# A change to a kernel

A Trainium2 kernel in Tile. Each change is traced through the code before it is run; then its result is given, and at the end why.

## The inputs

From the reference program:

~~~python
kernel_name = 'mk_gnn_preln_d1_gnn_r8_06bf6d'
_drawn_inputs = setup_inputs
def setup_inputs(seed: int=0):
    np.random.seed(seed)
    _w = jnp.asarray
    def _rec_inputs():
        import jax
        import jax.numpy as jnp
        _gk = jax.random.key(seed)
        x = -0.0003713 + 1 * jax.random.normal(jax.random.fold_in(_gk, 1), (12500, 256), jnp.float32)
        _s = jax.random.randint(jax.random.fold_in(_gk, 2), (100000,), 0, 12500, jnp.int32)
        _d = jax.random.randint(jax.random.fold_in(_gk, 3), (100000,), 0, 12500, jnp.int32)
        _loop = jnp.arange(12500, dtype=jnp.int32)
        src = jnp.concatenate([_s, _d, _loop])
        dst = jnp.concatenate([_d, _s, _loop])
        _o = jnp.argsort(dst, stable=True)
        src = src[_o]
        dst = dst[_o]
        edge_type_8 = jax.random.randint(jax.random.fold_in(_gk, 12), (212500,), 0, 8, jnp.int32)
        return (x, src, dst, edge_type_8)
    x, src, dst, edge_type_8 = _rec_inputs()
    def _L0_gnn_setup():
        import jax, jax.numpy as jnp
        import numpy as np
        N_NODES = 6250
        N_EDGES = 100000
        IN_FEAT = 256
        OUT_FEAT = 256
        NUM_RELS = 8
        ALPHA = 0.5
        key = jax.random.key(seed)
        k1, k2, k3, k4, k5, k6 = jax.random.split(key, 6)
        x = jax.random.normal(k1, (N_NODES, IN_FEAT), dtype=jnp.float32)
        edge_index = jax.random.randint(k2, (2, N_EDGES), 0, N_NODES, dtype=jnp.int64)
        edge_type = jax.random.randint(k3, (N_EDGES,), 0, NUM_RELS, dtype=jnp.int64)
        gain = float(np.sqrt(2.0))
        lim_w = gain * float(np.sqrt(6.0 / (IN_FEAT + OUT_FEAT)))
        weight = jax.random.uniform(k4, (NUM_RELS, IN_FEAT, OUT_FEAT), dtype=jnp.float32, minval=-lim_w, maxval=lim_w)
        loop_weight = jax.random.uniform(k5, (IN_FEAT, OUT_FEAT), dtype=jnp.float32, minval=-lim_w, maxval=lim_w)
        h_bias = jnp.zeros((OUT_FEAT,), dtype=jnp.float32)
        return {'edge_index': edge_index, 'x': x, 'edge_type': edge_type, 'weight': weight, 'h_bias': h_bias, 'loop_weight': loop_weight}
    _L0_gnn_all = _L0_gnn_setup()
    _L0_gnn_in = {k: v for k, v in _L0_gnn_all.items() if k in ('weight', 'h_bias', 'loop_weight')}
    del _L0_gnn_all
    return {'x': x, 'src': src, 'dst': dst, 'edge_type_8': edge_type_8, 'L0_gnn_weight': _L0_gnn_in['weight'], 'L0_gnn_h_bias': _L0_gnn_in['h_bias'], 'L0_gnn_loop_weight': _L0_gnn_in['loop_weight']}
def setup_inputs(seed=0):
    import zlib
    import numpy as np
    out = dict(_drawn_inputs(seed))
    spreads = {'L0_gnn_h_bias': (0.0, 0.31)}
    factors = {}
    for name, (base, spread) in spreads.items():
        noise = np.random.default_rng([zlib.crc32(name.encode()), seed]).standard_normal(out[name].shape)
        drawn = base * np.exp(spread * noise) if base else spread * noise
        out[name] = jnp.asarray(drawn.astype(out[name].dtype))
    for name, factor in factors.items():
        out[name] = (out[name] * factor).astype(out[name].dtype)
    return out
~~~

## The kernel

This version passes the check below. Parts that the changes do not touch are left out, as marked.

~~~python
import dataclasses
from contextlib import ExitStack
import concourse.bass as bass
import concourse.tile as tile
from concourse import mybir
from concourse.masks import make_identity, make_lower_triangular
from concourse._compat import with_exitstack
F32 = mybir.dt.float32
BF16 = mybir.dt.bfloat16
U8 = mybir.dt.uint8
I32 = mybir.dt.int32
AF = mybir.ActivationFunctionType
ALU = mybir.AluOpType
AX = mybir.AxisListType
PSUM = bass.MemoryType.PSUM
DRAM = bass.MemoryType.DRAM
SYNC_DEP = mybir.DependencyInfo(mybir.DependencyClass.Sync, mybir.DependencyReason.DATA)
DVE = mybir.EngineType.DVE
SP = mybir.EngineType.SP
ACT = mybir.EngineType.Activation
P = 128
EPS = 1e-5
# ... lines 23 to 29 stand in the diff
SHIFT = 7
LASTS = 22
PLACES = 32
TURNS = 256
NEAR = 8
WIN = 22
TAPER = 1
REACH = ((0, 13), (5, 17))
GROUP = 128
SLOTS = 6
CLEARED = 3
RING = GROUP * SLOTS
# ... lines 42 to 49 left out
CLOSE = 8
# ... lines 51 to 62 left out
PAIR = 2
# ... lines 64 to 69 left out
BATCH = 4
# ... lines 71 to 80 left out
ROOM = 5
SHARE = 1.15
OVERDUE = 24
REGS = 16
class Plan:
    def __init__(self, N, E):
        U = PAIR * P
        first = RAW * U
        self.parts = []
        if E > first:
            size = int((P * U - SPARE) * E / (E - N))
# ... lines 92 to 98 stand in the diff
        self.NT = NU * PAIR - (1 if self.EU <= P else 0)
        a = size / P if E > first else EDGES
        self.rate = N / E * a
# ... lines 102 to 108 stand in the diff
        self.starts = [0, *range(rest, N, GROUP)] if rest else list(range(0, N, GROUP))
        self.ends = self.starts[1:] + [N]
        self.NG = len(self.starts)
        self.last = [
            min([NU - 1, *(int((e + 2 - b) / a) + (g < self.NG - SOON) for a, b in self.low)])
            for g, e in enumerate(self.ends)]
        self.last[-1] = NU - 1
        self.first = [
            max(0, min(int((s - WIN - 2 - b) / a) for a, b in self.high) - 1) if s else 0
            for s in self.starts]
        self.blocks = [
            [k for k in range(1, NB)
# ... lines 121 to 128 stand in the diff
    E = src.shape[0]
    KC = D // P
    R = w.shape[2] // D
    with tc.tile_pool(name="gd", bufs=1, space=DRAM) as gd, \
            tc.tile_pool(name="gc", bufs=1) as gc, \
            tc.tile_pool(name="gs", bufs=1) as gs, \
            tc.tile_pool(name="gp", bufs=1, space=PSUM) as gp:
        hx = gd.tile([N * R, D], F32, name="hx")
        acc = gd.tile([N + P, D], F32, name="gacc")
        before = gc.tile([P, P], F32, name="before")
        make_lower_triangular(nc, before, val=1.0, diag=False)
        spare = gc.tile([P, 1], F32, name="spare")
        nc.gpsimd.iota(spare, pattern=[[0, 1]], base=N, channel_multiplier=1,
# ... lines 142 to 145 left out
        def at(a, start, n):
            return a[start : start + n] if isinstance(start, int) else a[bass.ds(start, n)]
        def nodes(d0, n):
            hr = gs.tile([P, D], F32, name="g_hr")
            nc.sync.dma_start(hr[:n], at(h32, d0, n))
            xr = gs.tile([P, D], F32, name="g_xr")
            nc.sync.dma_start(xr[:n], at(x, d0, n))
# ... lines 153 to 162 left out
            nc.sync.dma_start(at(acc, d0, n), xr[:n])
# ... lines 164 to 171 left out
            nc.sync.dma_start(
                at(hx.rearrange("(n r) d -> n r d", r=R), d0, n), hs[:n])
        def edges(e0, n):
            column = [[1, n], [1, 1]]
            c = {}
            for name, a in (("s", src), ("d", dst), ("t", etype)):
                i = gs.tile([P, 1], I32, name=f"g_{name}")
                nc.sync.dma_start(i[:n], at(a, e0, n).rearrange("(p q) -> p q", q=1))
# ... lines 180 to 182 left out
            nc.sync.dma_start(row[:n, :n], at(dst, e0, n).unsqueeze(0).to_broadcast([n, n]))
# ... lines 184 to 191 left out
            nc.vector.tensor_sub(away[:n], spare[:n], c["d"][:n])
# ... lines 193 to 209 left out
        for body, total in ((nodes, N), (edges, E)):
# ... lines 211 to 215 left out
        nc.sync.dma_start(out, acc[:N])
# ... lines 217 to 228 left out
):
    nc = tc.nc
    N, D = x.shape
    E = src.shape[0]
    R = weight.shape[0]
# ... lines 234 to 236 left out
    assert all(o + n <= WIN for o, n in REACH)
    assert KC * R * WIN <= 512
    plan = Plan(N, E)
    NT = plan.NT
    U = PAIR * P
    NU = plan.NU
    EU = plan.EU
    NB = plan.NB
    TB, SB = (R - 1).bit_length(), SHIFT
    assert R == 1 << TB and N << (TB + SB) < 1 << 24
    assert RAW <= P and RAW % REGS == 0 and WIDE - U < 1 << SB and BEFORE + EDGES < WIDE and PAIR * BEFORE <= WIDE - U
# ... lines 248 to 250 left out
    h32 = dram.tile([N, D], F32, name="h32")
    h32_bytes = h32.bitcast(U8).rearrange("n d -> (n d)").unsqueeze(0)
    const = ctx.enter_context(tc.tile_pool(name="const", bufs=1))
# ... lines 254 to 258 left out
    low = const.tile([P, NB], F32, name="low")
    high = const.tile([P, NB], F32, name="high")
    counts = const.tile([P, NB], F32, name="counts")
    line = const.tile([P, XG * GROUP], F32, name="line")
# ... lines 263 to 268 left out
    own = const.tile([P, 2], F32, name="own")
# ... lines 270 to 272 left out
    NK = -(-(N + plan.skew) // RING)
    wraps = const.tile([P, NK], F32, name="wraps")
    def row_of(u):
        return (0, u) if u < RAW else (1 + (u - RAW) // P, (u - RAW) % P)
    NARROWED = max(0, (row_of(NU - 1)[1] + 1 - TAPER) // PAIR * PAIR)
# ... lines 278 to 285 left out
    with ExitStack() as main:
# ... lines 287 to 292 left out
        small = main.enter_context(tc.tile_pool(name="small", bufs=4))
# ... lines 294 to 296 left out
        marks = main.enter_context(tc.tile_pool(name="marks", bufs=1))
        selves = main.enter_context(tc.tile_pool(name="selves", bufs=SLOTS + 1))
        types = main.enter_context(tc.tile_pool(name="types", bufs=2))
        ps_e = main.enter_context(tc.tile_pool(name="ps_e", bufs=1, space=PSUM))
        banks = [ps_e.tile([P, 512], F32, name=f"ps{i}") for i in range(BANKS)]
        ps_c = main.enter_context(tc.tile_pool(name="ps_c", bufs=1, space=PSUM))
        fixed = ps_c.tile([P, 512], F32, name="fixed")
        iota_f = fixed[:, :C]
        packed = fixed[:, C : C + WIDE].bitcast(I32)
        assert C + WIDE <= 512
        ps_d = main.enter_context(tc.tile_pool(name="ps_d", bufs=1, space=PSUM))
        pt = ps_d.tile([P, 512], F32, name="pt")
        ps_o = main.enter_context(tc.tile_pool(name="ps_o", bufs=1, space=PSUM))
# ... lines 310 to 316 stand in the diff
        landings = [tc.alloc_semaphore(f"landed{i}") for i in range(LANDINGS)]
        landed = {}
        state = {"h32": None}
        runs = {}
        def in_run(kind, i, last):
            name, count = runs.get(kind, (None, 0))
            key = f"{kind}{count}"
            if last:
                if name is not None:
                    tc.declare_fence(i.ins, group=key)
                runs[kind] = (None, count + 1)
# ... lines 328 to 335 left out
        def fill_in(b):
            nat = filled_in[b] = natural()
            nat["spans"] = small.tile([P, 2], I32, name="spans")
            if b == NB - 1:
                rows_ = plan.parts[b - 1][2]
                for name in "std":
                    nc.vector.memset(nat[name][(rows_ - 1) // 64 * 64 :], N if name == "d" else 0)
                nc.vector.memset(nat["spans"][:, 1:2], N)
        def load_indices(b):
# ... lines 345 to 347 left out
            if b == 0:
                for name, a in (("s", src), ("d", dst), ("t", etype)):
                    nc.sync.dma_start(nat[name][:, :U], bass.AP(
                        tensor=a.tensor, offset=a.offset, ap=[[U, P], [1, U]]))
                return nat
            start, stop, rows_ = plan.parts[b - 1]
            half = rows_ // 2
            tail = b == NB - 1
            back = stop - (rows_ - half) * EDGES - BEFORE
            for name, a, more in (("s", src, 0), ("d", dst, 1), ("t", etype, 0)):
                for r, n, begin in ((0, half, start - BEFORE), (half, rows_ - half - tail, back)):
                    nc.sync.dma_start(nat[name][r : r + n, : WIDE + more], bass.AP(
                        tensor=a.tensor, offset=a.offset + begin, ap=[[EDGES, n], [1, WIDE + more]]))
                if tail:
                    begin = stop - EDGES - BEFORE
                    nc.sync.dma_start(
                        nat[name][rows_ - 1 : rows_, : E - begin],
                        a[begin:E].rearrange("(p q) -> p q", p=1))
# ... lines 366 to 370 left out
        def turned(got, cols, to):
# ... lines 372 to 376 left out
            return [lambda: shared(
                turn, [(2, lambda: nc.vector.tensor_copy(to(), pt[:, :U]))], wait=SETTLE)]
        def work_tile(got, name, tag, dtype=F32):
            got[name] = ep.tile(
                [P, U if tag == 3 else WIDE], dtype, tag=f"work{tag}", name=name)
            return got[name]
        def core(got, name):
            return got[name][:, BEFORE : BEFORE + EDGES]
# ... lines 385 to 390 left out
        def compacted(got, bit, bits, n):
            def step(k):
# ... lines 393 to 397 left out
            return [lambda k=k: step(k) for k in range(bits)]
        def sources(b, got):
            if b == 0:
                def copy():
                    nc.vector.tensor_copy(work_tile(got, "sf", 2)[:, :U], got["s"][:, :U])
                return [copy, *turned(
                    got, "sf", lambda: gidx.setdefault(b, idx.tile([P, U], I32, name="gidx")))]
# ... lines 405 to 407 left out
            def layout():
                start, stop, n = plan.parts[b - 1]
# ... lines 410 to 413 left out
                nc.vector.tensor_scalar(
                    steps[:, v], rank, float(EDGES - U), float(-BEFORE), op0=ALU.mult, op1=ALU.add)
                nc.vector.scalar_tensor_tensor(
                    steps[:, v], later[:, v], float((U - EDGES) * n), steps[:, v],
                    op0=ALU.mult, op1=ALU.add)
                nc.vector.tensor_scalar(
                    own[:, v], rank, float(half - 1), float(stop - start - n * EDGES),
                    op0=ALU.is_equal, op1=ALU.mult)
                nc.vector.tensor_scalar(own[:, v], own[:, v], float(EDGES), None, op0=ALU.add)
                if n < P:
                    beyond = small.tile([P, 1], F32, name="beyond")
                    nc.vector.tensor_scalar(
                        beyond, rank, float(n), float(-EDGES - 1), op0=ALU.is_ge, op1=ALU.mult)
                    nc.vector.tensor_tensor(own[:, v], own[:, v], beyond, op=ALU.add)
            def spans():
                start, stop, n = plan.parts[b - 1]
# ... lines 430 to 438 left out
                nc.vector.tensor_scalar(
                    got["again"], apart, float(n * U - (stop - start)), middle[:, v],
# ... lines 441 to 457 left out
            def unpacks():
                nc.vector.tensor_single_scalar(
                    work_tile(got, "from", 5, I32)[:, :U], packed[:, :U], TB + SB,
                    op=ALU.logical_shift_right)
                nc.vector.tensor_scalar(
                    work_tile(got, "sf", 2)[:, :U], got["from"][:, :U], 0.0, float(N - 1),
                    op0=ALU.max, op1=ALU.min)
                nc.vector.tensor_single_scalar(
                    work_tile(got, "rest", 3, I32)[:, :U], packed[:, :U], (1 << (TB + SB)) - 1,
# ... lines 467 to 469 left out
            return [rises, *([layout] if fresh else []), spans, stays, shifts, codes, packs, *compacted(got, TB, SB, WIDE), unpacks,
                    *turned(got, "sf", lambda: gidx.setdefault(b, idx.tile([P, U], I32, name="gidx"))),
                    *kept_sources(b, got)]
        def last_edges(b, got):
# ... lines 474 to 477 left out
                    work_tile(got, "same", 5)[:, :EDGES], core(got, "s"), core(got, "d"),
                    op=ALU.is_equal)
            def ends():
# ... lines 481 to 483 left out
            def ours():
                got["ends"] = small.tile([P, 1], F32, name="number")
# ... lines 486 to 501 left out
                stops[b] = small.tile([P, 1], F32, name="ends")
                nc.vector.tensor_tensor(stops[b], firsts[b], got["ends"], op=ALU.add)
# ... lines 504 to 512 left out
            def begins():
                at = work_tile(got, "at", 0, I32)[:, :LASTS]
# ... lines 515 to 524 left out
        def columns(b, got):
# ... lines 526 to 528 left out
            def bases():
                if b == 0:
                    got["first"] = got["d"][:, 0:1]
                else:
# ... lines 533 to 535 left out
                    got["first"] = small.tile([P, 1], F32, name="first")
                    nc.vector.tensor_tensor(got["first"], up, got["from_"], op=ALU.add)
                got["base"] = small.tile([P, 1], F32, name="base")
                nc.vector.tensor_scalar(
                    got["base"], got["first"], low[:, b : b + 1], high[:, b : b + 1],
                    op0=ALU.max, op1=ALU.min)
            def plain():
                nc.vector.tensor_scalar(
                    work_tile(got, "col", 2)[:, :U], got["d"][:, :U], got["base"], None,
# ... lines 545 to 555 left out
            def plain_typed():
                nc.vector.scalar_tensor_tensor(
                    got["col"][:, :U], got["col"][:, :U], float(R), got["t"][:, :U],
# ... lines 559 to 564 left out
            def plain_sum():
                nc.vector.memset(counts[:, b : b + 1], 0.0)
                nc.vector.tensor_reduce(
                    counts[:RAW, b : b + 1], got["there"][:RAW, :U], AX.X, ALU.add)
            def offs():
                off = small.tile([P, 1], F32, name="off")
                nc.vector.tensor_tensor(off, got["from_"], got["base"], op=ALU.subtract)
                got["add"] = small.tile([P, PAIR], F32, name="add")
                for i, (_, o, _) in enumerate(halves):
# ... lines 574 to 577 left out
            def fits():
                fit = got["fit"] = small.tile([P, 1], F32, name="fit")
                nc.vector.scalar_tensor_tensor(
                    core(got, "stay"), line[:, :EDGES], got["own"], core(got, "stay"),
                    op0=ALU.is_lt, op1=ALU.mult, accum_out=fit)
                nc.vector.tensor_scalar(
                    fit, fit, got["ends"], got["own"], op0=ALU.add, op1=ALU.is_equal)
                far = small.tile([P, 4], F32, name="far")
                checks = [(got["again"], 0, U)]
                nc.vector.tensor_tensor(far[:, 0:1], got["first"], got["base"], op=ALU.subtract)
# ... lines 588 to 591 left out
                checks += [(far[:, i : i + 1], least, greatest) for i, least, greatest in (
                    (0, 0, WIN), (1, -NEAR, WIN), (2, 0, WIDE - U), (3, 0, WIDE - U))]
# ... lines 594 to 598 left out
            def there():
                nc.vector.tensor_scalar(
                    work_tile(got, "there", 1)[:, :U], line[:, :U], got["again"], None, op0=ALU.is_ge)
            def moved():
                work_tile(got, "col", 2)
                for i, (h, _, _) in enumerate(halves):
                    nc.vector.tensor_scalar(
                        got["col"][:, h], got["rest"][:, h], got["add"][:, i : i + 1], 0.0,
                        op0=ALU.add, op1=ALU.max)
            def to():
                for i, (h, _, n) in enumerate(halves):
# ... lines 610 to 614 left out
            def final():
                nc.vector.tensor_tensor(
                    got["col"][:, :U], got["col"][:, :U], got["there"][:, :U], op=ALU.mult)
            def valid():
                got["valid"] = small.tile([P, 1], F32, name="valid")
                nc.vector.scalar_tensor_tensor(
                    got["there"][:, :U], got["col"][:, :U], 0.0, got["there"][:, :U],
                    op0=ALU.is_gt, op1=ALU.mult, accum_out=got["valid"])
            def all_():
                nc.vector.scalar_tensor_tensor(
                    got["valid"], got["ends"], float(LASTS), got["valid"], op0=ALU.min, op1=ALU.add)
                nc.vector.tensor_tensor(
                    counts[:, b : b + 1], got["valid"], got["fit"], op=ALU.mult)
            if b == 0:
                return [
                    *kept_sources(b, got), bases, plain, plain_from, plain_to, plain_typed, plain_final, plain_sum, *turned(
                        got, "col", lambda: col.setdefault(b, cols.tile([P, U], F32, name="cols")))]
            return [bases, offs, fits, there, moved, to, final, valid, all_,
                    *turned(got, "col", lambda: col.setdefault(b, cols.tile([P, U], F32, name="cols")))]
# ... lines 634 to 653 left out
        def verdict(got):
# ... lines 655 to 659 left out
            def differs():
                nc.vector.tensor_scalar(flag, pt[0:1, 0:1], float(E), None, op0=ALU.not_equal)
# ... lines 662 to 666 left out
        done = {"norm": 0, "weights": False, "late": [], "tile": None, "free": 0, "step": False}
        def shared(first, then, ready=lambda: True, wait=0):
            if done["tile"] is None:
                first()
# ... lines 671 to 673 left out
            jobs.append((first, list(then), ready, done["tile"] + wait, done["step"]))
        def advance(t):
            if active:
                at, f, _ = active[0]
                if t is None and writes:
                    writes.pop(0)[2]()
                elif (t is None or at <= t) and not writes:
                    active.pop(0)
                    f()
                    if not active:
                        done["free"] = done["tile"] + ROOM
                return
            for k, (first, then, ready, at, of_step) in enumerate(jobs):
                if ready() and (t is None or max(at, done["free"]) <= t):
                    jobs.pop(k)
                    first()
                    active.extend((done["tile"] + d, f, of_step) for d, f in then)
                    return
        def step():
            while held():
                advance(None)
            done["step"] = True
            background.pop(0)[1]()
            done["step"] = False
        def held():
            return any(j[-1] for j in active) or any(j[-1] for j in jobs)
        def prepare(b):
# ... lines 701 to 706 stand in the diff
            k = min(XG, (N - d) // P)
            pieces += [(d, k, P)] if k else []
            if (N - d) // P < XG and (N - d) % P:
                pieces.append((d + k * P, 1, N - d - k * P))
        def rows_of(a, i):
            d, k, n = pieces[i]
            return a[d : d + k * n].rearrange("(k p) d -> p k d", p=n)
        bunch = []
        def moments(rows_, n, then, begun=None):
            if not bunch:
                bunch.append(small.tile([P, 2 * BATCH, 6], F32, name="stats") if begun is None else begun)
# ... lines 718 to 721 left out
            for row in rows_:
# ... lines 723 to 725 left out
                bunch.append(([row], n, None))
            bunch.append(([], n, then))
        def moments_by_scalar(stats, rows_, first):
            n = len(rows_)
            slots = stats[:, first : first + n, :]
            nc.vector.memset(slots, 0.0)
            for k, row in enumerate(rows_):
                nc.scalar.activation(
                    unused, row, AF.Identity, scale=1.0 / D, accum_out=slots[:, k, 1:2])
            for k, row in enumerate(rows_):
# ... lines 736 to 739 left out
        def close():
            if not bunch:
                return []
            stats, parts = bunch[0], bunch[1:]
            bunch.clear()
            rows_ = [(row, n) for r, n, _ in parts for row in r]
# ... lines 746 to 758 left out
            def after():
# ... lines 760 to 762 left out
                for j, (row, n) in enumerate(rows_):
                    nc.scalar.activation(
                        row, row, AF.Relu, bias=shift[:n, j : j + 1], scale=rstd[:n, j : j + 1])
                for _, _, then in parts:
# ... lines 767 to 770 left out
        def load_rows(i):
            if i < len(pieces):
                _, k, n = pieces[i]
                j = i % STAGED - ROWS
                if j < 0:
                    xts[i] = rowp.tile([P, XG, D], F32, tag="rows", name="xt")
                else:
                    xts[i] = w.rearrange("p c (a k d) -> p (c a) k d", k=XG, d=D)[:, j, :, :]
                nc.sync.dma_start(xts[i][:n, :k, :], rows_of(x, i))
        def norm_rows(i):
            d, k, n = pieces[i]
            xt = xts.pop(i)
            def rest():
# ... lines 784 to 786 left out
            moments([xt[:n, j, :] for j in range(k)], n, rest)
# ... lines 788 to 793 left out
        def filled(t):
            _, half, _ = place_of(t)
            return min(P, EU - half * P) if t // PAIR == NU - 1 and NB > 1 else P
        def single_rows(t):
            return ((t == NT - 1 or in_turn(t) and t + 2 * NEAR < NT)
                    and state["h32"] is not None and t // QUAD * QUAD >= state["h32"] + LATE + AHEAD)
        def begin_fetch(t):
# ... lines 801 to 803 left out
            for r, n, name in SOURCES:
                engine = SP if name == "SP" else ACT
                fetches[engine].append((
                    done["tile"] + HOLD,
                    lambda r=r, n=n, engine=engine: load_sources(t, r, n, engine)))
        def gather(t):
# ... lines 810 to 817 left out
            if single_rows(t) and t not in fetched and t - done["tile"] >= FAR:
# ... lines 819 to 821 left out
            at = i * P + u
            n = filled(t)
            of = direct[:, i : i + 1] if t < PAIR else gidx[b][:, at : at + 1]
# ... lines 825 to 835 left out
        def goal(t):
            lead = max(NEXT, AHEAD - max(0, t - NARROW) // SLOPE)
            lead = min(lead, max(CLOSE, (NT - t) // ENDING))
            return min(t + lead + 1, STARTED + STEEP * (t // PAIR * PAIR))
        def load_sources(t, r0, count, engine):
            b, _, u = place_of(t)
            _, vals = nc.values_load_multi_w_load_instructions(
                single[b][u : u + 1, r0 : r0 + count], engines=[engine],
                min_val=0, max_val=(N - 1) * D * 4,
# ... lines 845 to 847 left out
            def fetch_row(i, v):
# ... lines 849 to 853 left out
                if i == 0 and k >= COUNTERS:
                    tc.add_manual_dep(
                        j.ins, summed[k - COUNTERS], SYNC_DEP, reason="counter is at rest")
            for i, v in reversed(list(enumerate(vals))):
                fetches[engine].insert(0, (0, lambda i=i, v=v: fetch_row(i, v)))
        def fetch(n):
            for list_ in fetches.values():
                for _ in range(n):
                    if list_ and list_[0][0] <= done["tile"]:
# ... lines 863 to 880 left out
        def load_offsets(u0):
            n = min(REGS, NU - u0)
            b, q = row_of(u0)
            _, vals = nc.values_load_multi_w_load_instructions(
                place[b][0:1, q : q + n], engines=[DVE], min_val=0, max_val=RING - 1,
                skip_runtime_bounds_check_because="clamped to the ring where it is computed")
            for i, v in enumerate(vals):
                offsets[u0 + i] = v
        def edge_sums(at):
            final = NT % PAIR == 0 and at >= NT - PAIR and NT - 1 in fetched
            t = 2 * NT - PAIR - 1 - at if final else at
            m, o = msg.pop(t), oh.pop(t)
            if at % PAIR == 0:
# ... lines 894 to 896 left out
            i = at % PAIR
            b, half, _ = place_of(t)
            first, width = (R * n for n in reach_of(t))
            end = at == NT - 1 or i == PAIR - 1
            free = added.get(t // PAIR - BANKS)
# ... lines 902 to 910 left out
            for c in range(KC):
                j = nc.tensor.matmul(
                    ps[:, c, first : first + width], m[:used, c * P : (c + 1) * P], o[:used, :width],
# ... lines 914 to 920 left out
                else:
                    in_run("sums", j, (end or final) and (c == KC - 1 or at == NT - 1))
# ... lines 923 to 931 left out
        def add_sums(u, ps):
            empty = []
            for g in range(1, plan.NG):
                if plan.first[g] == u:
                    while plan.first[g] and (g, "slot") not in zeroed:
                        advance(None)
                    empty += [zeroed.pop(k) for k in [k for k in zeroed if k[0] == g]]
            at = offsets.pop(u)
            ps = ps.rearrange("p c (d r) -> p c r d", r=R)
            for c in [slice(0, KC)] if u < NU - 1 else [slice(c, c + 1) for c in range(KC)]:
                a = acc[:, c, :, bass.ds(at, WIN)]
# ... lines 943 to 945 left out
                added[u] = added[u, c.start] = i.ins
                for j in empty:
                    tc.add_manual_dep(i.ins, j.name, SYNC_DEP, reason="columns are empty")
        def slot(g):
            return (plan.starts[g] + plan.skew) % RING, plan.ends[g] - plan.starts[g]
        def clear(g):
# ... lines 952 to 954 left out
            zeroed[g, "slot"] = i.ins
        def turn_nodes(g, pool):
            n = plan.ends[g] - plan.starts[g]
            pst = pt[:, : KC * P].rearrange("p (c d) -> p c d", c=KC)
            def turn():
                rows_ = got["h", g // XG][:, g % XG, :]
# ... lines 961 to 967 left out
        def begin(g):
            s0, n = slot(g)
            q = g // XG
            o = plan.starts[g] - plan.starts[XG * q]
            turn, keep, pst = turn_nodes(g, selves)
            def own(r):
                of = typed[q][:, o : o + n].unsqueeze(1).to_broadcast([P, KC, n])
                i = nc.vector.scalar_tensor_tensor(
                    acc[:, :, r, s0 : s0 + n], of, float(r + 1), pst[:, :, :n],
                    op0=ALU.is_equal, op1=ALU.mult)
                in_run("own", i, r == R - 1)
                if r == R - 1:
                    zeroed[g, "slot"] = i.ins
            def write():
# ... lines 982 to 988 stand in the diff
            for k, b in enumerate(plan.blocks[q]):
                m = marks.tile([P, 2, XG * GROUP], BF16, tag=f"mark{k}", name="mark")
                for i, edge in enumerate((firsts[b], stops[b])):
                    in_run("marks", nc.vector.tensor_scalar(
                        m[:, i, :], line, edge, float(-plan.starts[XG * q]),
                        op0=ALU.subtract, op1=ALU.is_ge), b == plan.blocks[q][-1] and i == 1)
                marked[q].append((b, m))
        def find_types(q):
            def find():
                parts = [(b, m, i) for b, m in marked.pop(q) for i in range(2)]
                for b, m, i in parts:
                    in_run("types", nc.tensor.matmul(
                        pt[: PLACES + LASTS], loops[b][:, i, :], m[:, i, :],
                        start=(b, m, i) == parts[0], stop=(b, m, i) == parts[-1]),
                        (b, m, i) == parts[-1])
            def kinds_of():
                of = marks.tile([P, 2, XG * GROUP], BF16, tag="mark0", name="of")
                nc.vector.tensor_tensor(
                    of[:LASTS, 0, :].rearrange("p (h n) -> p h n", n=TURNS),
                    pt[PLACES : PLACES + LASTS, :].rearrange("p (h n) -> p h n", n=TURNS),
                    line[PLACES : PLACES + LASTS, :TURNS].unsqueeze(1).to_broadcast(
                        [LASTS, XG * GROUP // TURNS, TURNS]), op=ALU.is_equal)
                nc.vector.tensor_tensor(
                    of[:LASTS, 1, :], of[:LASTS, 0, :], pt[:LASTS, :], op=ALU.mult)
                marked[q] = of[:LASTS, 1, :]
            shared(find, [(2, kinds_of)])
            def spread():
                nc.tensor.matmul(pt, ones_b[:LASTS], marked.pop(q), start=True, stop=True)
            def types_of():
                typed[q] = types.tile([P, XG * GROUP], BF16, name="types")
                nc.vector.tensor_copy(typed[q], pt)
            shared(spread, [(1, types_of)], lambda: q in marked, wait=SETTLE)
        got = {}
        def shorts(q):
            return int(plan.ends[XG * q] - plan.starts[XG * q] < P)
        def load_groups(name, table, q):
            if XG * q >= plan.NG:
                return
            groups = list(range(XG * q, min(plan.NG, XG * (q + 1))))
            rows_ = got[name, q] = rowp.tile([P, XG, D], F32, tag="rows", name=f"{name}r")
            short = shorts(q)
            for g in groups[:short]:
                n = plan.ends[g] - plan.starts[g]
                nc.sync.dma_start(rows_[:n, g % XG, :], table[plan.starts[g] : plan.ends[g]])
            if groups[short:]:
                nc.sync.dma_start(
                    rows_[:, short : len(groups), :],
                    table[plan.starts[groups[short]] : plan.ends[groups[-1]]].rearrange(
                        "(k p) d -> p k d", p=P))
        def group_ahead(g):
            q, k = divmod(g, XG)
            def load(q):
                load_groups("x", x, q)
                if q < plan.typed:
                    load_groups("h", h32, q)
# ... lines 1044 to 1050 stand in the diff
                work.append((0.4, turned_nodes))
            if k == XG - 2:
                work.append((0.0, lambda: load(q + 1)))
            return work
        def wrap(g):
            i = nc.vector.tensor_add(
                acc[:, :, :, 0:WIN], acc[:, :, :, 0:WIN], acc[:, :, :, RING : RING + WIN])
            tc.add_manual_dep(i.ins, added[plan.last[g - 1]].name, SYNC_DEP, reason="sums complete")
            nc.vector.memset(acc[:, :, :, RING : RING + WIN], 0.0)
        def behind(i):
            tc.add_manual_dep(i.ins, latest["unit"], SYNC_DEP, reason="behind the last edges")
        def group_work(g):
            d0 = plan.starts[g]
            s0, n = slot(g)
            first_dep = set()
            final = plan.NG - 1 if plan.NG > SLOTS + 1 else None
            def biased(g):
                q, k = divmod(g, XG)
                n = plan.ends[g] - plan.starts[g]
                rows_ = got["x", q]
                nc.vector.tensor_add(rows_[:n, k, :], rows_[:n, k, :], outs[g % 2][:n, 1, :])
            def product(r, c, g=g):
                n = plan.ends[g] - plan.starts[g]
                if (r, c) == (R, 0):
                    while g == final and final - 2 not in finished:
                        late.pop(0)[1]()
                    got["out", g] = outs[g % 2][:, 0, :]
                if r == R:
                    while ("self", g) not in got:
                        advance(None)
# ... lines 1081 to 1087 left out
                if (r, c) == (R, 0) and g < 2:
                    tc.add_manual_dep(i.ins, done["bias"], SYNC_DEP, reason="one engine at a time")
                if r < R and c not in first_dep:
                    first_dep.update(range(KC) if g != final else [c])
                    of = added[plan.last[g]] if g != final else added[plan.last[g], c]
                    tc.add_manual_dep(i.ins, of.name, SYNC_DEP, reason="sums complete")
            def finish():
                finished.add(g)
                q, k = divmod(g, XG)
# ... lines 1097 to 1100 left out
                if final is not None and g != final and done["tile"] >= NT - HELD:
                    alone = rows_[:n, k, :]
                    stores.append((NT, lambda: nc.sync.dma_start(out[d0 : d0 + n], alone)))
                elif XG * (q + 2) >= plan.NG:
                    alone = rows_[:n, k, :]
                    stores.append((done["tile"] + STORE, lambda: nc.sync.dma_start(out[d0 : d0 + n], alone)))
                elif n < P:
                    nc.sync.dma_start(out[d0 : d0 + n], rows_[:n, k, :])
                elif k == XG - 1:
                    first = plan.starts[XG * q + shorts(q)]
                    to, of = out[first : d0 + n].rearrange("(k p) d -> p k d", p=P), rows_[:, shorts(q) :, :]
                    stores.append((done["tile"] + STORE, lambda: nc.sync.dma_start(to, of)))
                b = g + SLOTS
                q, k = divmod(b, XG)
                if b == XG * plan.typed:
# ... lines 1116 to 1124 stand in the diff
                        load_groups("h", h32, q + 1)
                    if k == XG - 2 and q >= plan.typed:
                        mark(q + 1)
                    if k == XG - 1 and q >= plan.typed:
                        find_types(q + 1)
            def last():
                done["late"].append((done["tile"] + REST, finish))
            def sooner(g):
                return final is not None and g > final - LOOPS
            if sooner(g + PAIR) and g + PAIR <= final:
                ended = finish
                def finish():
                    ended()
                    now = done["tile"]
                    for c in range(KC):
                        queue.append((now, now, 0.55, lambda c=c: product(R, c, g + PAIR)))
            work = []
            for r in ([] if sooner(g) else [R]) + list(range(R)):
                for c in range(KC):
                    work.append((0.55, lambda r=r, c=c: product(r, c)))
            if g == final:
                work = [(0.55, lambda r=r, c=c: product(r, c)) for c in range(KC) for r in range(R)]
            work.append((0.0, last))
            if final is not None and g == final - 1:
                work.append((0.0, lambda: biased(final)))
            return work
        with tc.manual_schedule():
            load = prepare(0)
            direct = const.tile([P, PAIR], I32, name="direct")
            with nc.allow_non_contiguous_dma(reason="one unit's indices, a column a tile"):
                nc.scalar.dma_start(direct, src[:U].rearrange("(i p) -> p i", p=P))
# ... lines 1156 to 1159 left out
            iota_i = marks.tile([P, XG * GROUP], I32, tag="mark0", name="iota_i")
            nc.gpsimd.iota(iota_i, pattern=[[1, XG * GROUP]], base=0, channel_multiplier=0)
            tid = small.tile([P, NB], I32, name="tid")
            nc.gpsimd.iota(tid[:, 0:1], pattern=[[0, 1]], base=0, channel_multiplier=1)
            nc.gpsimd.iota(tid[:, 1:], pattern=[[P, NB - 1]], base=RAW, channel_multiplier=1)
# ... lines 1165 to 1178 left out
            for bound, lines in ((low, plan.low), (high, plan.high)):
                whole = small.tile([P, NB], I32, name="whole")
                f = small.tile([P, NB], F32, name="bound_f")
                nc.vector.tensor_scalar(f, tid, *lines[0], op0=ALU.mult, op1=ALU.add)
                for a, b in lines[1:]:
# ... lines 1184 to 1186 left out
                nc.vector.tensor_scalar(
                    whole, f, 0.0, float(max(0, N - WIN)), op0=ALU.max, op1=ALU.min)
# ... lines 1189 to 1197 left out
            for i, (o, n) in enumerate(REACH):
# ... lines 1199 to 1213 left out
            for g in range(min(CLEARED, plan.NG)):
                clear(g)
            background += [(4 * (g - CLEARED), lambda g=g: clear(g))
                           for g in range(CLEARED, min(SLOTS, plan.NG))]
            def load_weights():
                bias_in = got["bias"] = rowp.tile([P, XG, D], F32, tag="rows", name="biasr")[:, 0, :]
# ... lines 1220 to 1226 left out
            def scale_weights():
                for o in outs:
                    i = nc.vector.tensor_copy(o[:, 1, :], got["bias"])
                done["bias"] = i.ins.name
# ... lines 1231 to 1233 left out
                done["weights"] = True
            def norms_end(t):
                state["h32"] = t + AHEAD
                load_weights()
                background.append((t + 6, scale_weights))
                background.sort(key=lambda a: a[0])
            def blocks_ahead(t):
                for b in range(1, NB):
                    if b == NB - 1 > 1 and t == PAIR * (RAW + P * (b - 1)) - PREP - SOONER:
                        fill_in(b)
                    if t == max(0, PAIR * (RAW + P * (b - 1)) - PREP):
                        for k, f in enumerate(prepare(b) if b > 1 else ahead):
                            if b > 1 or k:
                                background.append((t + ((LOADED if b > 1 else EARLY) + k if k else 0), f))
# ... lines 1248 to 1251 left out
            def batch(t, n=BATCH):
                done["scaled"] = t + n
# ... lines 1254 to 1263 left out
            def issue(t):
# ... lines 1265 to 1268 left out
                while queue and (budget > 0 and t >= queue[0][0] or t >= queue[0][1]):
# ... lines 1270 to 1274 left out
            late = done["late"]
            next_group = 0
            load_offsets(0)
            done["norm"] = FIRST
            for t in range(0, 2 * BATCH, BATCH):
                after += batch(t)
                while len(after) > 1:
# ... lines 1282 to 1284 left out
            for t in range(NT):
                done["tile"] = t
                if t + FAR >= gathered and single_rows(t + FAR):
                    begin_fetch(t + FAR)
                while gathered < min(NT, goal(t)):
                    gather(gathered)
                    gathered += 1
                while t < NT - HELD and stores and stores[0][0] <= t:
# ... lines 1293 to 1299 left out
                if t % BATCH == BATCH - 1:
                    if done["norm"] < len(pieces):
                        after = batch(t + 1 + BATCH)
                    elif done["scaled"] <= t + 1 + 2 * BATCH:
                        after = batch(done["scaled"], 2 * BATCH)
                        after.append(lambda t=done["scaled"]: begin_batch(t))
                elif done["norm"] < len(pieces):
                    for i in range(1 if NT > 400 else 20):
                        if done["norm"] < len(pieces):
                            norm_rows(done["norm"])
                            done["norm"] += 1
                            if t % BATCH % 2 or NT <= 400 or done["norm"] == len(pieces):
                                after += close()
                    if NT <= 400:
                        for f in after:
                            f()
                        after = []
                    if done["norm"] == len(pieces):
                        for f in after:
                            f()
                        after = []
                        norms_end(t)
# ... lines 1322 to 1329 stand in the diff
                    credit -= 0.83
                advance(t)
                while writes and credit > 0:
                    _, cost, f = writes.pop(0)
                    credit -= cost
                    f()
                if active:
                    advance(t)
                if not active:
                    advance(t)
                while (background and background[0][0] <= t and not held()
                       and (credit > 0 or background[0][0] <= t - OVERDUE)):
                    step()
# ... lines 1343 to 1345 left out
                if t % PAIR == PAIR - 1 or t == NT - 1:
                    waiting.append((t // PAIR, ps))
                while waiting and (len(waiting) > LAG or t >= NT - SOON * PAIR):
                    u, ps = waiting.pop(0)
                    add_sums(u, ps)
                    while (next_group < plan.NG and plan.last[next_group] <= u
                           and (done["weights"] or (NT <= 400 and done["norm"] == len(pieces)))):
                        g = next_group
                        while background and NT <= 400:
                            step()
                        until = PAIR * (plan.first[g + SLOTS] - 3) - REST if g + SLOTS < plan.NG else NT - 1
                        ready = t + max(0, min(DELAY, NT - 1 - t - 2 * DELAY))
                        if g >= plan.NG - SOON:
                            ready = t + (g < plan.NG - 1)
                        until = max(ready, min(until, ready + int(GROUP / plan.rate * PAIR)))
                        if g >= plan.NG - SOON:
                            until = min(until, ready + DELAY)
                        if g + 1 < plan.NG and (g + 1) % SLOTS == 0:
# ... lines 1364 to 1366 left out
                        if g + 1 < plan.NG:
                            work[-8:-8] = group_ahead(g + 1)
                        for c, f in work:
                            queue.append((ready, until, c, f))
# ... lines 1371 to 1373 left out
            while background:
                step()
            while held():
                advance(None)
            while stores:
                behind(stores.pop(0)[1]())
            state["general"] = nc.values_load(flag[0:1, 0:1], min_val=0, max_val=1)
            while queue or late:
# ... lines 1382 to 1385 left out
                while stores:
# ... lines 1387 to 1390 left out
def kernel(**inputs):
# ... lines 1392 to 1398 left out
    for name in _INS:
        a = _np.ascontiguousarray(inputs[name])
        arrays[f"in_{name}_dram"] = a
        args.append(nc.dram_tensor(f"in_{name}_dram", a.shape, _mybir.dt.from_np(a.dtype), kind="ExternalInput").ap())
    shape = tuple(inputs["x"].shape)
    args.append(nc.dram_tensor("out_0_dram", shape, _mybir.dt.float32, kind="ExternalOutput").ap())
# ... lines 1405 to 1408 left out
~~~

## The check

Each version is built for the chip and then run in the instruction-level simulator with its race detector on. The run must end, and the outputs must be finite and agree with the reference within bounds. A version can fail by a data race, a semaphore race, a deadlock, NaN or inf, wrong values, a read of memory that it has not written, or a refusal by the build. The simulator fills memory that was never written with NaN and refuses most reads of bytes that still belong to an earlier tile. Tile gives a tile its slot at its first write; tiles of one tag take their slots in the order in which the code first writes them, while other ready work may be reordered; a deadlock over slots is found when the kernel is built.

## Change 1, to the kernel above

~~~diff
--- before.py
+++ after.py
@@ -23,7 +23,7 @@
 ALPHA = 0.5
 XG = 4
 EDGES = 272
-RAW = 80
+RAW = 64
 SPARE = 42
 BEFORE = 32
 WIDE = 336
@@ -92,7 +92,9 @@
             whole = -(-(E - first) // size) - 1
             self.parts = [(first + k * size, first + (k + 1) * size, P) for k in range(whole)]
             at = first + whole * size
-            self.parts.append((at, E, -(-int((E - at) * (E - N) / E + SPARE) // U)))
+            rest, spare = (E - at) * (E - N) / E, SPARE * ((E - at) / size) ** 0.5
+            self.parts.append((at, E, -(-int(rest + spare) // U)))
+            assert spare - 1 <= self.parts[-1][2] * U - rest <= U - spare
         self.NU = NU = RAW + sum(n for _, _, n in self.parts) if E > first else -(-E // U)
         self.EU = U if E > first else E - (NU - 1) * U
         self.NB = NB = 1 + len(self.parts)
@@ -102,7 +104,8 @@
         s = 6.5 * (E / 4) ** 0.5 + EDGES
         lines = [(U, 0), (a, first - RAW * a)]
         last = (1.05 * a, 1.05 * (first - RAW * a) - 0.05 * E - 0.8 * EDGES + s)
-        self.low = [(a * N / E, (b - s) * N / E) for a, b in [*lines, last]]
+        begin = (0.95 * a, 0.95 * (first - RAW * a) - 0.8 * EDGES + s)
+        self.low = [(a * N / E, (b - s) * N / E) for a, b in [*lines, last, begin]]
         self.high = [(a * N / E, (b + s) * N / E) for a, b in lines]
         rest = N % GROUP if N > GROUP else 0
         self.skew = GROUP - rest if rest else 0
@@ -121,8 +124,11 @@
              if max(a * (RAW + P * (k - 1)) + b for a, b in self.low) <= e + NEAR
              and max(a * min(NU - 1, RAW + P * k - 1) + b for a, b in self.high) + WIN + LASTS + 2 >= s]
             for s, e in zip(self.starts[::XG], self.starts[XG::XG] + [N])]
-        self.typed = min([q for q, b in enumerate(self.blocks) if b], default=len(self.blocks))
-        assert XG * self.typed >= SLOTS
+        reach = max(a * RAW + b for a, b in self.low)
+        self.own = min([g for g, e in enumerate(self.ends) if reach <= e + NEAR], default=self.NG)
+        self.typed = -(-self.own // XG)
+        assert self.own >= SLOTS or self.NG <= SLOTS
+        assert not any(self.blocks[: self.own // XG])
 def general_path(tc, x, src, dst, etype, bias, out, h32, w, wl, ident):
     nc = tc.nc
     N, D = x.shape
@@ -310,7 +316,7 @@
         outs = [ps_o.tile([P, 2, D], F32, name=f"po{i}") for i in range(2)]
         msg, oh, offsets, kind = {}, {}, {}, {}
         firsts, stops, loops, marked, typed, gidx, col = {}, {}, {}, {}, {}, {}, {}
-        added, zeroed, listed, finished = {}, {}, set(), set()
+        added, zeroed, listed, finished, sought = {}, {}, set(), set(), set()
         single, fetches, stores = {}, {SP: [], ACT: []}, []
         counters = [tc.alloc_semaphore(f"rows{i}") for i in range(COUNTERS)]
         fetched, summed = {}, {}
@@ -701,6 +707,7 @@
             got = {}
             return [
                 lambda: got.update(load_indices(b)), *sources(b, got), *last_edges(b, got),
+                *([begin_mixed] if b == 1 and plan.own < XG * plan.typed else []),
                 *columns(b, got), *places(b, got), *(verdict(got) if b == NB - 1 else [])]
         pieces = []
         for d in range(0, N, XG * P):
@@ -982,7 +989,16 @@
                 for r in range(R):
                     writes.append((g, 0.42, lambda r=r: own(r)))
             shared(turn, [(2, write), (2, keep)], lambda: q in typed)
+        def begin_mixed():
+            done["step"] = False
+            mark(plan.typed - 1)
+            find_types(plan.typed - 1)
+            for g in range(plan.own, XG * plan.typed):
+                begin(g)
         def mark(q):
+            while q - 1 >= 0 and q - 1 in sought and q - 1 not in typed:
+                advance(None)
+            sought.add(q)
             while any(b not in listed for b in plan.blocks[q]):
                 step()
             marked[q] = []
@@ -1044,7 +1060,7 @@
             work = []
             if g == 0:
                 work.append((0.0, lambda: load(0)))
-            if q < plan.typed:
+            if g < plan.own:
                 def turned_nodes():
                     turn, keep, _ = turn_nodes(g, early)
                     shared(turn, [(2, keep)])
@@ -1116,9 +1132,9 @@
                     mark(q)
                     find_types(q)
                 if b < plan.NG:
-                    if q < plan.typed:
+                    if b < plan.own:
                         clear(b)
-                    else:
+                    elif q >= plan.typed:
                         begin(b)
                 if q + 1 >= plan.typed and XG * (q + 1) < plan.NG:
                     if k == max(XG // 4, SLOTS - XG * q):
@@ -1322,8 +1338,8 @@
                 if t % QUAD == 2 and t + LEAD + QUAD - 2 < NT:
                     onehots(t + LEAD + QUAD - 2)
                     credit -= 0.89
-                if t % (PAIR * REGS) == 0 and t // PAIR + REGS < NU:
-                    load_offsets(t // PAIR + REGS)
+                if (t + CLOSE) % (PAIR * REGS) == 0 and t // PAIR + CLOSE // 2 < NU:
+                    load_offsets(t // PAIR + CLOSE // 2)
                 ps = edge_sums(t)
                 while late and late[0][0] <= t:
                     late.pop(0)[1]()
~~~

### Trace

1. The hunks, in order.
- `RAW` 80 to 64: moves `first`, `NU`, block starts.
- Last part's rows use a scaled `spare`; new assert.
- `begin` line joins `plan.low`; touches `last`, `blocks`, `low`.
- `plan.own` is new, `typed` derives from it; two asserts.
- `sought` set.
- `begin_mixed` joins block 1's steps: `mark`, `find_types`, `begin`; touches `pt`, tags `mark0`, `types`, `selves`, ring slots of `acc`.
- `mark` waits for `typed[q-1]`.
- `group_ahead` and `finish` test `plan.own`.
- `load_offsets` moves to a new `t`.

2. Plan numbers. U = 256, `first` = 16384. `size` = int(32726 × 1.0625) = 34771. E − first = 196116, so `whole` = 6 − 1 = 5, `at` = 190239, E − at = 22261. `rest` = 20951.5, `spare` = 42 × 0.8001 = 33.6. Rows = ceil(20985/256) = 82. The assert reads 32.6 ≤ 20992 − 20951.5 = 40.5 ≤ 222.4 and holds. NB = 7, NU = 64 + 640 + 82 = 786, NT = 1572. `RAW % REGS` = 0.

3. `own` and `typed`. a = 271.65, s = 6.5 × 230.5 + 272 = 1770, N/E = 1/17. At unit 64 both `lines` give (16384 − 1770)/17 = 859.6. `begin` gives (0.95 × 16384 − 217.6)/17 = 902.8. `last` gives (17203 − 10625 − 217.6)/17 = 374. `reach` = 902.8. N % 128 = 84, `skew` = 44, ends 84, 212, ..., 852, 980. 902.8 ≤ e + 8 first holds at 980, so `own` = 7, `typed` = 2, 7 ≥ SLOTS holds. `blocks[0]` has e = 468, and 902.8 ≤ 476 is false, so it is empty. `blocks[1]` has e = 980; block 1 passes both tests (high at unit 191 is about 3113), block 2 starts near 2890. `blocks[1]` = [1]. 7 < 8, so `begin_mixed` runs, with `mark(1)`, `find_types(1)`, `begin(7)`.

4. Is the `begin` line a valid lower bound? At unit 64 it sits at edge 15347 against a true position near 16384, a margin of 1037 edges. Edge count below node 960 is binomial over 200000 draws with p = 0.077, deviation about 119. The margin is over eight deviations; further on `begin` falls below `lines[1]` after about 54 units, when 734 − 13.58k < 0. If a bound fails, `counts` differ from E and `flag` selects the general path.

5. Who fills each slot? `slot(7)`: (852 + 44) % 768 = 128, n = 128, the columns of group 1 ((84 + 44) = 128). Groups 0 to 5 are cleared at the start. `finish(0)` has b = 6 < 7 and calls `clear(6)`. `finish(1)` has b = 7, q = 1: `b < plan.own` is false and `q >= plan.typed` is false, so it does nothing. `finish(2)` has b = 8 = XG × typed: `mark(2)`, `find_types(2)`, `begin(8)`. Slot 7 depends only on `begin_mixed`, and `own(r)` overwrites `acc[:, :, r, 128:256]`. Can this write come before group 1's products have read those columns?

6. When `begin_mixed` is traced. Block 1 is prepared at t = max(0, 128 − PREP), step k due at t + EARLY + k. PREP, EARLY and the step counts are left out. Its place is after `last_edges` and before `columns` and `places`; `load_offsets(64)` needs `place[1]`, and now runs at t = 120. Tile 128's `onehots` needs `col[1]`, LEAD + QUAD - 2 tiles ahead. So `begin_mixed` is traced before about t = 120, and its jobs follow through `advance`, as `done["step"] = False` leaves them unheld.

7. When group 1 is read. `last[1]` = min over lines of int((214 − b)/a): lines[0] gives (214 + 104.1)/15.06 = 21; `begin` has slope 15.18 and intercept (0.95 × (16384 − 17385.6) − 217.6)/17 = −68.8, giving int(282.8/15.18) = 18. So `last[1]` = 18, tile about 37 + LAG. Group work also needs `done["weights"]`, set 6 tiles after `norms_end`. There are 26 pieces (24 of 512 rows, then 212 rows as one piece of 128 and one of 84). One piece is normed on three of four tiles, from FIRST, so norms end by about t = 35 and weights by about 41. `first[7]` = int((852 − 24 − 104.1)/15.06) − 1 = 47 from lines[0]; lines[1] gives (828 − 45.2)/15.98 = 48, less 1 is 47. `until` for group 1 is 2 × 44 − REST ≤ 88, capped at ready + 272. Products of group 1 are forced out by t = 88, and `finish(1)` by about 88.

8. The deadline on slot 7. `add_sums(47)` runs near t = 95 + 2·LAG and spins `while plan.first[g] and (g, "slot") not in zeroed: advance(None)`. `advance` does not run `background`; if `begin_mixed` has not been stepped by then, the trace never ends. Moving it this early must be consistent with PREP. In the old version the first typed group, 8, had `first` about 55 with `mark` stepping the background from `finish(2)` near t ≤ 104, so block 1's `last_edges` were reachable by then. The new lower bound is t ≈ 95 and the upper bound from step 5 is that `own(7)` come after group 1's products. The window is roughly t = 45–88 to 95. No printed line ties `begin(7)` to `finished` containing 1: the only condition is `lambda: q in typed`. In the old code `begin(b)` was called only from `finish(b − SLOTS)`, and that ordering is removed for group 7.

9. Which side of the window is met? With blocks needing many steps (rises, layout, spans, stays, shifts, codes, packs, 7 compactions, unpacks, turn, kept sources, last edges, then nine column steps, turn, places) and gathers running AHEAD tiles in front needing `gidx[1]` for tile 128, `sources` must finish well before 128 − lead. The branch `max(0, ...)` and the prefetched `ahead` for b = 1 indicate the start at t = 0 when PREP ≥ 128, with steps due at EARLY + k. About 35 steps precede `begin_mixed`, placing it near EARLY + 35, with the two `pt` jobs and `begin` some 20 tiles later (ROOM 5, SETTLE). `turn` in `begin(7)` reads `got["h", 1]`, loaded by `group_ahead(2)` inside group 1's work list at `work[-8:-8]`, before group 1's last eight entries. If the turn ran earlier, the trace would raise a KeyError; if within those eight entries, `own` would overwrite sums that seven products still read. `own` writes trail by two tiles and drain on credit. The constants deciding this are left out.

10. `mark0` pressure. `mark(1)` writes `mark` and `find_types(1)` then `of` in the one-slot tag; `find` reads `mark` before `kinds_of` writes `of`. The new loop in `mark(2)` waits until `typed[1]` exists, so `spread` has read `of` before the slot is rewritten. `sought` holds 1 only after `begin_mixed`; `mark(2)` comes at finish(2).

11. `selves` has 7 slots; `keep(7)` lives until `product(R, 7)`, while groups 8 to 13 take six more: 7 in all. `group_ahead(7)` skips the early turn since 7 < 7 is false, and `("self", 7)` comes from `begin`.

12. `load_offsets`. Fires at t = 24, 56, ..., with u0 = 12 + 4 = 16, 32, ...; unit 16's sum is added at t ≥ 33. Last u0 = 784, n = 2. u0 = 64 maps to block 1 row 0, and 16-row loads never cross a block.

13. Weighing. Asserts, slot counts and offsets close. The riskiest new access is `own(r)` into `acc[..., 128:256]`, ordered after group 1's reads only by trace timing set in left-out constants; group 1 is ready near t = 45 and forced by 88. An early write gives wrong values, or a race with the dynamic add; neither is certain from the printed lines. The forecast leans to a pass.

Verdict before the run: it passes the check (chance of passing: 57 in 100).

### Result

The version passed the check.

## Why change 1 passed

A near version deadlocked:

~~~text
DeadlockException: Deadlock detected!
Tile of_2158 (needed by I-2159, InstTensorTensor from kernel.py::1021) is waiting for a slot of tag 'mark0' of pool 'marks' (bufs=1); all of that tag's slots are held by mark_2137.
If the tiles on a line above must be live at the same time, raise bufs= for their tag or give some of them another tag.
  line 1420, in kernel: with _tile.TileContext(nc) as tc:
~~~

From that version to this one:

~~~diff
--- before.py
+++ after.py
@@ -317,5 +317,5 @@
         msg, oh, offsets, kind = {}, {}, {}, {}
         firsts, stops, loops, marked, typed, gidx, col = {}, {}, {}, {}, {}, {}, {}
-        added, zeroed, listed, finished = {}, {}, set(), set()
+        added, zeroed, listed, finished, sought = {}, {}, set(), set(), set()
         single, fetches, stores = {}, {SP: [], ACT: []}, []
         counters = [tc.alloc_semaphore(f"rows{i}") for i in range(COUNTERS)]
@@ -997,6 +997,7 @@
                 begin(g)
         def mark(q):
-            while marked:
+            while q - 1 >= 0 and q - 1 in sought and q - 1 not in typed:
                 advance(None)
+            sought.add(q)
             while any(b not in listed for b in plan.blocks[q]):
                 step()
@@ -1338,5 +1339,5 @@
                     onehots(t + LEAD + QUAD - 2)
                     credit -= 0.89
-                if (t + PAIR * CLOSE) % (PAIR * REGS) == PAIR * CLOSE // 2 and t // PAIR + CLOSE // 2 < NU:
+                if (t + CLOSE) % (PAIR * REGS) == 0 and t // PAIR + CLOSE // 2 < NU:
                     load_offsets(t // PAIR + CLOSE // 2)
                 ps = edge_sums(t)
~~~

The tightest place is tag `mark0` in `marks` (`bufs=1`), shared by the `mark` and `of` tiles. `begin_mixed` adds `mark(1)` and `find_types(1)` off the group rhythm. Before the change, the calls came from `finish`: `mark(2)` at b = 8 and `mark(3)` at b = 10, likely far enough apart.

The deciding rule comes from the message and the code: one slot, so `of` of q−1 must be written before `mark` of q.

The near version waited `while marked:`. `find` runs `marked.pop(q)`, and only `kinds_of`, queued by `shared(find, [(2, kinds_of)])`, refills it with `marked[q] = of[:LASTS, 1, :]`. In that gap the dict is empty, so the next `mark` passes and takes the slot. That matches the message: `of_2158` (I-2159) waits for `mark0`, held by `mark_2137`. Freeing it needs the next `find`, which writes `pt` and so must follow the read of `pt` in the blocked `kinds_of`. The pair is likely q = 1 and q = 2; the message does not name it.

This version waits `while q - 1 >= 0 and q - 1 in sought and q - 1 not in typed`. `typed[q]` is set only in `types_of`, after `spread` has read `of`, so the wait covers the gap. The chip: not run.

The trace in hindsight. Step 10 named the deciding wait; step 13 ranked `own(r)` above it.

False:
- Step 3: "about 3113": unit 191 gives 3097. "near 2890": 2905.
- Step 7: "`last[1]` = 18" drops `+ (g < self.NG - SOON)`: 19 (NG = 98, `SOON` unprinted). "ready + 272": int(128/15.98 × 2) = 16. "37 + LAG": `waiting` holds units of two tiles, so it is about 39 + 2·LAG.
- Step 8: "lower bound" and "upper bound" are swapped: t ≈ 95 is the latest point, and group 1's products set the earliest.
- Step 11: "groups 8 to 13 take six more": `begin(13)` comes from `finish(7)`, after `product(R, 7)`; five.

Steps 6, 8 and 9 rested on unprinted `PREP`, `EARLY` and step counts. The pass shows that, for this plan in the simulator, the build ends and `own` for group 7 does not spoil group 1's sums; the passing version keeps that untied ordering.

To carry over. When a change adds a call to a multi-stage job whose tiles share a `bufs=1` tag, check that the trace-time wait before the next job stays true through every stage. A dict that one stage pops and a later stage refills leaves a gap.
